# A change to a kernel

A Trainium2 kernel in Tile. Each change is traced through the code before it is run; then its result is given, and at the end why.

## The inputs

The reference program's inputs, by name, type and shape:

~~~text
x: float32 [8, 256, 256]
ctx_1024: float32 [8, 77, 256]
fside_BxS2_0: float32 [8, 77]
mask_BxS2_bk0: bool [8, 77]
g_xattn: float32 [4]
g_ffn: float32 [4]
L0_xattn_Wq: float32 [256, 256]
L0_xattn_bq: float32 [256]
L0_xattn_Wk: float32 [256, 256]
L0_xattn_bk: float32 [256]
L0_xattn_Wv: float32 [256, 256]
L0_xattn_bv: float32 [256]
L0_ffn_gate_w: float32 [8, 256]
L0_ffn_gate_bias: float32 [8]
L0_ffn_w1: float32 [8, 256, 256]
L0_ffn_w3: float32 [8, 256, 256]
L0_ffn_w2: float32 [8, 256, 256]
L0_ffn_sw1: float32 [512, 256]
L0_ffn_sw3: float32 [512, 256]
L0_ffn_sw2: float32 [256, 512]
L1_xattn_Wq: float32 [256, 256]
L1_xattn_Wk: float32 [256, 256]
L1_xattn_Wv: float32 [256, 256]
L1_xattn_Wo: float32 [256, 256]
L1_ffn_centroids: float32 [8, 256]
L1_ffn_ln_g: float32 [8, 256]
L1_ffn_ln_b: float32 [8, 256]
L1_ffn_w1: float32 [8, 256, 1024]
L1_ffn_b1: float32 [8, 1024]
L1_ffn_w2: float32 [8, 1024, 256]
L1_ffn_b2: float32 [8, 256]
L2_xattn_ln_x_g: float32 [256]
L2_xattn_ln_x_b: float32 [256]
L2_xattn_ln_l_g: float32 [256]
L2_xattn_ln_l_b: float32 [256]
L2_xattn_q_gamma: float32 [64]
L2_xattn_k_gamma: float32 [64]
L2_xattn_W_q: float32 [256, 256]
L2_xattn_W_kv: float32 [256, 512]
L2_xattn_W_out: float32 [256, 256]
L2_xattn_b_out: float32 [256]
L2_ffn_Ws1: float32 [256, 128]
L2_ffn_Ws2: float32 [128, 256]
L2_ffn_W1: float32 [8, 256, 128]
L2_ffn_W2: float32 [8, 128, 256]
L2_ffn_Wr: float32 [256, 8]
L3_xattn_Wq: float32 [256, 256]
L3_xattn_bq: float32 [256]
L3_xattn_Wkv: float32 [256, 512]
L3_xattn_bkv: float32 [512]
L3_xattn_Wp: float32 [256, 256]
L3_xattn_bp: float32 [256]
L3_ffn_Wg: float32 [256, 8]
L3_ffn_bg: float32 [8]
L3_ffn_We: float32 [8, 256, 256]
L3_ffn_be: float32 [8, 256]
~~~

## The kernel

This version passes the check below. Parts that the changes do not touch are left out, as marked.

~~~python
from contextlib import ExitStack
import concourse.bass as bass
import concourse.tile as tile
from concourse import mybir
from concourse.masks import make_identity
from concourse._compat import with_exitstack
F32 = mybir.dt.float32
F32R = mybir.dt.float32r
BF16 = mybir.dt.bfloat16
I32 = mybir.dt.int32
AF = mybir.ActivationFunctionType
ALU = mybir.AluOpType
AX = mybir.AxisListType
P = 128
B, S, S2, D = 8, 256, 77, 256
NT = B * S // P
E = 8
EPS = 1e-5
NEG = -3.0e38
# ... lines 20 to 29 stand in the diff
    ("L0_bq", 2), ("L0_bk", 2), ("L2_xg", 2), ("L2_xb", 2), ("L2_lg", 2), ("L2_lb", 2),
    ("L3_bq", 2), ("L3_bk", 2),
):
    COLS[_name] = _n
    _n += _w
NCOLS = _n
ROWS = {}
_n = 0
for _name, _w in (
    ("g", 8), ("L0_gbias", 8), ("L3_bg", 8), ("L0_bv", 256), ("L2_bout", 256), ("L2_qg", 64),
    ("L2_kg", 64), ("L3_bv", 256), ("L3_bp", 256), ("fill", NT), ("page", 2 * E * E),
    ("first", TILES2), ("wrap", NB - 1),
):
    ROWS[_name] = (_n, _n + _w)
# ... lines 44 to 52 stand in the diff
    extra = list(extra)
    works = iter(works)
    more = True
    turn = 0
    while more or live or extra:
        if more and turn % every == 0:
            new = next(works, None)
            if new is None:
                more = False
            else:
                new = new if isinstance(new, list) else [new]
                live[:0] = new[:1]
                live += new[1:]
        turn += 1
        for w in list(live):
            if next(w, "end") == "end":
                live.remove(w)
        for w in list(extra):
            if next(w, "end") == "end":
                extra.remove(w)
def once(ready, work):
# ... lines 74 to 76 left out
def f32(ap):
    return ap.bitcast(F32)
@with_exitstack
def tile_gated_blocks(ctx: ExitStack, tc: tile.TileContext, a, out):
    nc = tc.nc
    const = ctx.enter_context(tc.tile_pool(name="const", bufs=1))
    act = ctx.enter_context(tc.tile_pool(name="act", bufs=1))
    small = ctx.enter_context(tc.tile_pool(name="small", bufs=4))
    dram = ctx.enter_context(tc.tile_pool(name="dram", bufs=1, space=bass.MemoryType.DRAM))
    ps2 = ctx.enter_context(tc.tile_pool(name="ps2", bufs=3, space=bass.MemoryType.PSUM))
    ps1 = ctx.enter_context(tc.tile_pool(name="ps1", bufs=5, space=bass.MemoryType.PSUM))
    def score_bank(name):
        return ps2.tile([P, 512], F32, tag="score", name=name)
    def one_bank(name):
        return ps1.tile([P, 512], F32, tag="one", name=name)
    def T(tag, shape, name, dt=F32):
        return act.tile(shape, dt, tag=tag, bufs=BUFS[tag], name=name)
# ... lines 94 to 98 left out
    rows = const.tile([P, NROWS], F32, tag="rows", name="rows")
# ... lines 100 to 102 left out
    def after(ins, earlier, why):
        tc.add_manual_dep(
            ins, earlier.name,
            mybir.DependencyInfo(mybir.DependencyClass.Sync, mybir.DependencyReason.DATA),
            reason=why,
        )
    def weights(src, name):
# ... lines 110 to 112 left out
    ident = const.tile([P, P], F32, tag="ident", name="ident")
    make_identity(nc, ident)
    identr = const.tile([P, P], F32R, tag="identr", name="identr")
# ... lines 116 to 122 left out
    ones = const.tile([P, P], BF16, tag="ones", name="ones")
# ... lines 124 to 141 left out
    head8 = blocks(8, 16, "head8")
    head4 = const.tile([P, 4], F32, tag="head4", name="head4")
# ... lines 144 to 147 left out
    def row(name, n=P):
        lo, hi = ROWS[name]
# ... lines 150 to 154 left out
    def lower(dst, src, high):
        nc.vector.tensor_tensor(dst, src, f32(high), ALU.subtract)
    def mm3(o, pairs, last=True):
        n = len(pairs)
        for i, ((lh, ll), (rh, rl)) in enumerate(pairs):
            nc.tensor.matmul(o, lh, rh, start=(i == 0), stop=False)
            nc.tensor.matmul(o, lh, rl, start=False, stop=False)
            nc.tensor.matmul(o, ll, rh, start=False, stop=last and i == n - 1)
# ... lines 163 to 165 left out
    def normalize(src, dst, n, name, np_=P, twice=None, by_act=True, also=None):
        mv = small.tile([P, 8, 2], F32, tag="mv", name=f"mv{name}")
        for j in range(n):
            st = small.tile([P, 6], F32, tag="st", name=f"st{name}_{j}")
# ... lines 170 to 172 left out
        last = []
# ... lines 174 to 207 left out
        xn = T(tag, [P, 2, D], f"xn_{name}_{b}")
        last = normalize(lambda j: x[2 * b + j], lambda j: xn[:, j, :], 2, f"{name}_{b}")
        return xn, last[-1]
    def transposed(src, name):
        pt = one_bank(f"pt_{name}").rearrange("p (c q) -> p c q", c=2)
# ... lines 213 to 218 left out
    def two_parts(pt, name, tags=("xTh", "xTl")):
# ... lines 220 to 225 left out
        src = a[f"wattn{layer}"]
        n = src.shape[2]
        st = weights(src.rearrange("p c n -> p (c n)"), f"wst{layer}")
# ... lines 229 to 231 left out
        if layer in (1, 3):
# ... lines 233 to 243 left out
        st = T(tags[0], shape, f"cxs_{name}")
# ... lines 245 to 251 left out
        half = B * S2 // 2
# ... lines 253 to 264 left out
    def normed_out(t, av, heads, w, gate, name):
        hd = D // heads
        avv = av[:, : heads * (hd + 1)].rearrange("p (h d) -> p h d", d=hd + 1)
        rec = small.tile([P, 16, 1], F32, tag="rec", name=f"rec_{name}_{t}")
        nc.vector.reciprocal(rec[:, :heads, :], avv[:, :, hd : hd + 1])
        o = T("o", [P, D], f"o_{name}_{t}")
        nc.vector.tensor_tensor(
            o.rearrange("p (h d) -> p h d", d=hd),
            avv[:, :, :hd],
            rec[:, :heads, :].to_broadcast([P, heads, hd]),
            ALU.mult,
        )
        yield
        po = one_bank(f"po_{name}_{t}")[:, :D].rearrange("p (c q) -> p c q", c=2)
        for c in range(2):
            nc.tensor.transpose(po[:, c, :], o[:, c * P : (c + 1) * P], ident)
        oh = T("oTh", [P, 2, P], f"oTh_{name}_{t}", F32R)
        ol = T("oTl", [P, 2, P], f"oTl_{name}_{t}", F32R)
        nc.scalar.copy(oh, po)
        lower(ol, po, oh)
        yield
        py = one_bank(f"py_{name}_{t}")
        mm3(py[:, :D], list(zip(chunks((oh, ol), 0, P), chunks(w, 768, 1024))))
        add_scaled(t, py[:, :D], gate)
    def attention0(extra):
        w = attn_weights(0)
        gate = th[:, 0:1]
# ... lines 292 to 304 left out
        done = set()
        def work(b, got):
            qT = got["q"]
            ps = one_bank(f"s_L0_{b}")
            psv = ps[:, : 2 * S2].rearrange("p (j k) -> p j k", k=S2)
# ... lines 310 to 319 left out
            first = nc.vector.tensor_reduce(m[:, :2, :], psv, AX.X, ALU.max).ins
            if not cleared:
                clear(first)
            sp = T("sp", [P, 2, S2], f"sp_L0_{b}")
# ... lines 324 to 328 left out
            pT = T("pT", [S2, 2 * P], f"pT_L0_{b}")
            nc.scalar.activation(pT, pt[:S2, : 2 * P], AF.Exp)
            yield
            for j in range(2):
                t = 2 * b + j
                av = one_bank(f"av_L0_{t}")
# ... lines 335 to 343 left out
        def prepare(b, got):
            xn, _ = norm_seq(b, "A0")
            yield
            xT = two_parts(transposed(xn, f"A0_{b}"), f"A0_{b}")
            yield
            qT = got["q"] = T("a", [P, 2, 256], f"qT_L0_{b}")
            pq = one_bank(f"pq_L0_{b}").rearrange("p (c q) -> p c q", c=2)
            for c in range(2):
                mm3(pq[:, c, :], list(zip(chunks(w, c * P, (c + 1) * P), chunks(xT, 0, 256))))
                nc.vector.tensor_scalar(qT[:, c, :], pq[:, c, :], col("L0_bq", c), None, ALU.add)
        def works():
            got = [{} for _ in range(B)]
            for n in range(B + 2):
                yield ([work(n - 2, got[n - 2])] if n > 1 else []) + (
                    [prepare(n, got[n])] if n < B else []
                )
        skewed(works(), 2, extra(done))
    def key_biases():
        src = T("b", [2, B * S2], "fside")
        nc.sync.dma_start(out=src, in_=a["fside"].partition_broadcast(2))
        kb = T("b", [2, B * S2], "kb", F32R)
        part = T("b", [2, B * S2], "fside_hi")
        nc.vector.tensor_copy(kb, src)
# ... lines 367 to 379 stand in the diff
        n = B * 8 * 34
        vp = R[:, :n].rearrange("p (b g d) -> p b g d", b=B, d=34)
        vr = R[:, n : 2 * n].rearrange("p (b h d) -> p b h d", b=B, d=17)
        nc.gpsimd.memset(R[:, :n], 0.0)
        nc.gpsimd.memset(vp[:K0, :, :, 16:17], 1.0)
        nc.gpsimd.memset(vp[K0:, :, :, 33:34], 1.0)
        mask16 = last8[: 8 * K1].unsqueeze(1).to_broadcast([8 * K1, 2, 8])
        nc.gpsimd.memset(R[:, n : 2 * n], 0.0)
        def put_keys(c, cs, pk):
            h, l = (k[:, c, cs] for k in khl)
            if kbias is None:
                nc.scalar.copy(h, pk)
                lower(l, pk, h)
            else:
                nc.scalar.activation(h, pk, AF.Identity, bias=col(kbias, c))
                nc.vector.scalar_tensor_tensor(
                    l, pk, col(kbias, c), f32(h), ALU.add, ALU.subtract
# ... lines 397 to 402 stand in the diff
            mm3(pv[:, :D], list(zip(chunks(cx, 0, P), chunks(w, 512, 768))))
            mm3(pv[: 8 * K1, D:], list(zip(chunks(cx, P, CD), chunks(w, 512, 768))))
            pvp = pv[:, :D].rearrange("p (g i d) -> p g i d", i=2, d=16)
            pvr = pv[: 8 * K1, D:].rearrange("p (h d) -> p h d", d=16)
            if vbias is None:
                for i in range(2):
                    s = slice(K0 * i, K0 * (i + 1))
                    nc.scalar.copy(vp[s, b, :, 17 * i : 17 * i + 16], pvp[s, :, i, :])
            else:
                vb = row(vbias).rearrange("p (g i d) -> p g i d", i=2, d=16)
                for i in range(2):
                    s = slice(K0 * i, K0 * (i + 1))
                    nc.vector.tensor_tensor(
                        vp[s, b, :, 17 * i : 17 * i + 16], pvp[s, :, i, :], vb[s, :, i, :], ALU.add
                    )
                nc.vector.tensor_tensor(
                    pv[: 8 * K1, D:], pv[: 8 * K1, D:], row(vbias, 8 * K1), ALU.add
                )
            nc.vector.tensor_tensor(
                vr[: 8 * K1, b, :, :16].rearrange("p (c h) d -> p c h d", c=2),
                pvr.rearrange("p (c h) d -> p c h d", c=2),
                mask16.unsqueeze(3).to_broadcast([8 * K1, 2, 8, 16]), ALU.mult,
            )
            nc.gpsimd.tensor_copy(
                vr[: 8 * K1, b, :, 16:17].rearrange("p (c h) d -> p c h d", c=2),
# ... lines 428 to 507 stand in the diff
            xn, normed[b] = norm_seq(b, f"A{layer}")
# ... lines 509 to 522 stand in the diff
            q = got["q"] = (
                T("qh", [P, 2, 256], f"qh_{L}_{b}", F32R),
                T("ql", [P, 2, 256], f"ql_{L}_{b}", F32R),
            )
            pq = one_bank(f"pq_{L}_{b}").rearrange("p (c q) -> p c q", c=2)
            for c in range(2):
                mm3(pq[:, c, :], list(zip(chunks(w, c * P, (c + 1) * P), chunks(xT, 0, 256))))
            if qbias is None:
                nc.scalar.copy(q[0], pq)
                lower(q[1], pq, q[0])
            else:
                for c in range(2):
                    nc.scalar.activation(
                        q[0][:, c, :], pq[:, c, :], AF.Identity, bias=qbias[:, c : c + 1]
                    )
                    nc.vector.scalar_tensor_tensor(
# ... lines 539 to 555 stand in the diff
            nc.gpsimd.tensor_tensor(
                ss[:np_, i : i + 16], ss[:np_, i : i + 16], half_down[:np_, :], ALU.pow
            )
    def attention2():
        w = attn_weights(2)
        gate = th[:, 2:3]
        bout = row("L2_bout")
        nc.vector.tensor_scalar(bout, bout, gate, None, ALU.mult)
# ... lines 564 to 570 stand in the diff
        vc = R[:S2, B * D : B * D + B * 260].rearrange("p (b h d) -> p b h d", b=B, d=65)
        cx = T("w", [S2, B, D], "cx")
        nc.sync.dma_start(out=cx, in_=a["ctx"])
        normalize(lambda b: cx[:, b, :], lambda b: cx[:, b, :], B, "cx", S2, by_act=False)
# ... lines 575 to 577 left out
        half = B * S2 // 2
        for c in range(2):
            for n in range(2):
                pt = one_bank(f"pt_cx_{c}_{n}")
                for i in range(4):
                    nc.tensor.transpose(
                        pt[:, i * S2 : (i + 1) * S2],
                        cx[:, 4 * n + i, c * P : (c + 1) * P],
                        ident[:S2, :S2],
                    )
                nc.scalar.activation(
                    cxT[:, c, n * half : (n + 1) * half], pt[:, :half],
                    AF.Identity, bias=col("L2_xb", c), scale=col("L2_xg", c),
                )
        nc.scalar.copy(ch, cxT)
# ... lines 593 to 615 left out
        nk = S + S2
        done = set()
        away = []
        def prepare(b, got, fetch):
            fetch(b, normed.get(b - 2))
            yield
            xn = T("xn", [P, 2, D], f"xn_A2_{b}")
# ... lines 623 to 659 left out
            nc.vector.tensor_tensor(
                qk.rearrange("p j (h d) -> p (j h) d", d=64),
                qk.rearrange("p j (h d) -> p (j h) d", d=64),
                ss.rearrange("p j h -> p (j h)").unsqueeze(2).to_broadcast([P, 16, 64]), ALU.mult,
            )
            k = qk[:, :, D:].rearrange("p j (h d) -> p j h d", d=64)
            nc.gpsimd.tensor_tensor(
                k, k, gam.unsqueeze(1).to_broadcast([P, 2, 4, 64]), ALU.mult
            )
            qs = T("b", [P, 2, 4, P], f"qs_{b}", F32R)
            kh = T("a", [P, 2, 4, P], f"kh_{b}", F32R)
            kl = T("kdl", [P, 2, 256], f"kl_{b}", F32R)
            qv = qk[:, :, :D].rearrange("p j (g i d) -> p j g i d", i=2, d=64)
            qsv = qs.rearrange("p j (g i) d -> p j g i d", i=2)
            for i in range(2):
                hi = qsv[:, :, :, i, 64 * i : 64 * i + 64]
                nc.scalar.copy(hi, qv[:, :, :, i, :])
                nc.vector.tensor_tensor(
                    qsv[:, :, :, i, 64 - 64 * i : 128 - 64 * i], qv[:, :, :, i, :], f32(hi),
                    ALU.subtract,
                )
            for i in range(2):
                nc.scalar.copy(kh[:, :, :, 64 * i : 64 * i + 64], k)
# ... lines 683 to 689 stand in the diff
                nc.scalar.copy(ckh[:, :, 64 * i : 64 * i + 64], kb)
            nc.vector.tensor_tensor(
                ckl.rearrange("p (h d) -> p h d", d=64), kb, f32(ckh[:, :, :64]), ALU.subtract
            )
            yield
            qT = T("a", [P, 4, 256], f"qT_L2_{b}", F32R)
            for g in range(2):
                pt = one_bank(f"ptq_L2_{b}_{g}").bitcast(F32R)
                for i in range(2):
                    for j in range(2):
                        nc.tensor.transpose(
                            pt[:, i * 256 + j * P : i * 256 + (j + 1) * P],
                            qs[:, j, 2 * g + i, :], identr,
                        )
                nc.scalar.copy(
# ... lines 705 to 707 left out
            kth = T("kdh", [P, 4, nk + 1], f"kth_{b}", F32R)
            ktl = T("kdl", [P, 2, nk + 1], f"ktl_{b}", F32R)
            for h in range(6):
                pt = one_bank(f"ptk_L2_{b}_{h}").bitcast(F32R)
                i = h % 2
                for j in range(2):
                    src = kh[:, j, h, :] if h < 4 else kl[:, j, i * P : (i + 1) * P]
                    nc.tensor.transpose(pt[:, j * P : (j + 1) * P], src, identr)
                src = ckh[:, h, :] if h < 4 else ckl[:, i * P : (i + 1) * P]
                nc.tensor.transpose(pt[:, S : nk + 1], src, identr[: S2 + 1, : S2 + 1])
                nc.scalar.copy(kth[:, h, :] if h < 4 else ktl[:, i, :], f32(pt[:, : nk + 1]))
            got["a"] = qT, kth, ktl, vl
# ... lines 720 to 726 stand in the diff
                    h = 2 * c + i
                    ps = score_bank(f"s_L2_{t}_{h}")
                    r = slice(64 * i, 64 * i + 64)
                    q = qT[:, h, j * P : (j + 1) * P]
                    nc.tensor.matmul(ps[:, : nk + 1], q, kth[:, h, :], start=True, stop=False)
                    nc.tensor.matmul(
                        ps[:, : nk + 1], q[r], ktl[r, c, :], start=False, stop=True
                    )
                    nc.vector.tensor_tensor(
                        ps[:, S:nk], ps[:, S:nk], away[0][:, b, :], ALU.add
                    )
                    nc.vector.tensor_reduce(m[:, h, :], ps[:, :nk], AX.X, ALU.max)
                    nc.vector.tensor_scalar(
# ... lines 740 to 746 stand in the diff
                for h in range(4):
                    nc.tensor.transpose(
# ... lines 749 to 755 stand in the diff
            av = one_bank(f"av_L2_{t}")
            for h in range(4):
# ... lines 758 to 764 stand in the diff
                    )
                if h == 1:
                    yield
            yield from normed_out(t, av, 4, w, gate, "L2")
            done.add(t)
        normed = {}
        def works(fetch):
            got = [{} for _ in range(B)]
            for n in range(B + 2):
                new = [prepare(n, got[n], fetch)] if n < B else []
                yield ([work(2 * n - 4, got[n - 2])] if n > 1 else []) + new
                yield [work(2 * n - 3, got[n - 2])] if n > 1 else []
        def run(fetch, extra):
            kept = T("sp", [P, B, S2], "kept", mybir.dt.uint8)
            nc.sync.dma_start(
                out=kept.rearrange("p b k -> p (b k)"), in_=a["mask"].partition_broadcast(P)
            )
            away.append(T("w", [P, B, S2], "away"))
            nc.vector.tensor_scalar(away[0], kept, 1.0, -NEG, ALU.subtract, ALU.mult)
            skewed(works(fetch), 2, extra(done))
        return run
    def rt(name, n=E, nt=TB, bufs=None):
        tag = "route" if n == E else "gate" if name.startswith("gate") else "route1"
        bufs = {"route": 14, "gate": 2 * NB, "route1": 10}[tag]
        return small.tile([P, nt, n], F32, tag=tag, bufs=bufs, name=name)
# ... lines 790 to 816 left out
    def two_best(s, name):
        best1, hot1 = first_best(s, f"{name}_1")
        rest = rt(f"rest_{name}", nt=s.shape[1])
# ... lines 820 to 834 left out
    class Slots:
        def __init__(self, ntiles, name):
            self.n, self.name = ntiles, name
            self.hb = small.tile([P, NT, E], BF16, tag="hb", bufs=1, name=f"hb_{name}")
            self.has = small.tile([P, NB + 1, E], F32, tag="has", bufs=1, name=f"has_{name}")
# ... lines 840 to 844 left out
            self.new = small.tile([P, NB, E], F32, tag="new", bufs=1, name=f"new_{name}")
# ... lines 846 to 938 left out
    class Places:
# ... lines 940 to 975 left out
        def gather(self, b, pos, behind):
            n = min(self.n, (b // 2 + 1) * TB * len(pos[0]) + E - 1)
            for k in range(len(pos[0])):
                for t in (2 * b, 2 * b + 1):
                    ins = nc.gpsimd.indirect_dma_start(
# ... lines 981 to 990 left out
                    if behind is not None:
                        tc.add_manual_dep(
# ... lines 993 to 996 left out
                            reason="earlier sequences come first",
                        )
        def run(self, pos, eid, srcs, work, late=False):
            def works():
                for i in range(self.n):
                    if i % 4 == 0:
                        n = min(4, self.n - i)
                        xt = self.tiles(i, n)
                        yt = T("sp", [P, 4, D], f"yt_{self.name}_{i}")
                    e = nc.sync.value_load(eid[0:1, i : i + 1], min_val=0, max_val=E - 1)
                    w = [
                        weights(src[bass.ds(e, 1), :, :].rearrange("o p f -> p (o f)"),
                                f"w{k}_{self.name}_{i}")
                        for k, src in enumerate(srcs)
                    ]
                    one = self.one(work, i, xt[:, i % 4, :], w, e, yt, i % 4, n, i - i % 4)
                    yield [iter(()), one] if late else one
            skewed(works())
            return lambda b, behind=None: self.gather(b, pos, behind)
        def one(self, work, i, xt, w, e, yt, j, n, i0):
# ... lines 1017 to 1033 left out
    def halves_of_two(name):
        both = [
# ... lines 1036 to 1040 left out
        return lambda b: both[b // 4][:, b % 4]
    def when_done(done, k):
        return lambda: all(t in done for t in range(k * TB, (k + 1) * TB))
    def gates_of(hots, scores, scale, name):
        gates = []
        for c, hot in enumerate(hots):
# ... lines 1047 to 1049 left out
            nc.vector.tensor_reduce(g, prod, AX.X, ALU.add)
            nc.vector.tensor_scalar(g, g, scale, None, ALU.mult)
            gates.append(g)
        return gates
    def routes(route, done, first=()):
        def each():
            yield from first
            for k in range(NB):
                yield from once(when_done(done, k), route(k))
        return [each()]
    def shareds(shared, got):
        for b in range(B):
# ... lines 1062 to 1078 stand in the diff
        got = [{} for _ in range(B)]
        normed = []
        def route(k):
            if not normed:
                normed.append(halves_of_two("F0"))
            xns = []
            logits = rt(f"logits0_{k}", nt=TB)
            for b in (2 * k, 2 * k + 1):
                xn = normed[0](b)
                normalize(lambda j: x[2 * b + j], lambda j: xn[:, j, :D], 2, f"F0_{b}")
                xns.append(xn)
                yield
                pt = transposed(xn, f"F0_{b}")
                xT = plain_features(pt, f"F0_{b}")
                got[b]["x"] = two_parts(pt, f"F0_{b}", ("fTh", "fTl"))
# ... lines 1094 to 1141 left out
        def extra(done):
            return routes(route, done, shared_weights()) + [shareds(shared, got)]
        def run(before):
            eid = slots.experts()
            attend = before()
            fetch = places.run(pos, eid, [a["w0"]], work)
            return lambda extra: attend(fetch, extra)
        def work(name, pt, w, e, y, gate):
            xT = plain_tokens(pt, name)
            yield
            w = w[0]
            w13 = w[:, :1024].rearrange("p (i c f) -> p i c f", i=2, c=2)
            w2 = w[:, 1024:1536].rearrange("p (f d) -> p f d", d=D)
            pu = one_bank(f"pu_{name}")
            puv = pu.rearrange("p (i f q) -> p i f q", i=2, f=2)
            for i in range(2):
                for f in range(2):
                    for dc in range(2):
                        nc.tensor.matmul(
                            puv[:, i, f, :], w13[:, i, dc, f * P : (f + 1) * P], xT[:, dc, :],
                            start=(dc == 0), stop=(dc == 1),
                        )
            h = T("oTl", [P, 2, P], f"h_{name}")
            nc.scalar.activation(h, puv[:, 0], AF.Silu)
            nc.vector.tensor_tensor(h, h, puv[:, 1], ALU.mult)
            yield
            py = one_bank(f"py_{name}")
            for f in range(2):
                nc.tensor.matmul(
                    py[:, :D], h[:, f, :], w2[:, f, :], start=(f == 0), stop=(f == 1)
                )
            nc.vector.tensor_scalar(y, py[:, :D], gate, None, ALU.mult)
# ... lines 1174 to 1190 left out
        places = Places(TILES1, "F1")
# ... lines 1192 to 1223 left out
        def extra(done):
            return routes(route, done)
# ... lines 1226 to 1267 left out
    def experts2():
# ... lines 1269 to 1279 left out
        places = Places(TILES1, "F2")
        slots = Slots(TILES1, "F2")
        pos = []
        got = [{} for _ in range(B)]
# ... lines 1284 to 1348 left out
        def extra(done):
            return routes(route, done, shared_weights()) + [shareds(shared, got)]
        def run(before):
            eid = slots.experts()
            attend = before()
            fetch = places.run(pos, eid, [a["w2"]], work)
            return lambda extra: attend(fetch, extra)
        def work(name, pt, w, e, y, gate):
            xT = plain_tokens(pt, name)
            yield
            w = w[0]
            pu = one_bank(f"pu_{name}")
            for dc in range(2):
                nc.tensor.matmul(
                    pu[:, :P], w[:, dc * P : (dc + 1) * P], xT[:, dc, :],
                    start=(dc == 0), stop=(dc == 1),
                )
            h = T("oTl", [P, P], f"h_{name}")
            square_relu(h, pu[:, :P])
            yield
            py = one_bank(f"py_{name}")
            nc.tensor.matmul(py[:, :D], h, w[:, 256:512], start=True, stop=True)
            nc.vector.tensor_scalar(y, py[:, :D], gate, None, ALU.mult)
        return extra, run
    def experts3():
        tg = th[:, 7:8]
        w3 = []
        def split_weights(c):
            wh = T("w", [P, 2048], f"w3h_{c}", F32R)
            wl = T("w", [P, 2048], f"w3l_{c}", F32R)
            for lo in (0, 1024):
                st = T("a", [P, 1024], f"w3_{c}_{lo}")
# ... lines 1381 to 1385 left out
        def work(b):
            name = f"F3_{b}"
            xn, _ = norm_seq(b, "F3", "a")
# ... lines 1389 to 1424 left out
        def extra(done):
            def pipeline():
                for c in range(2):
                    yield from split_weights(c)
                live = []
                b, turn = 0, 4
                while b < B or live:
                    if b < B and turn >= 4 and {2 * b, 2 * b + 1} <= done:
                        live.append(work(b))
                        b += 1
                        turn = 0
                    turn += 1
                    for w in list(live):
                        if next(w, "end") == "end":
                            live.remove(w)
                    yield
            return [pipeline()]
        return extra
    for t in range(2, NT):
        nc.scalar.dma_start(out=x[t], in_=x_in[t])
    gatew = const.tile([P, 4, 2, E], F32, tag="gatew", name="gatew")
    nc.scalar.dma_start(out=gatew, in_=a["gatew"])
    ebias = const.tile([E, D], F32, tag="ebias", name="ebias")
    nc.scalar.dma_start(out=ebias, in_=a["ebias"])
    scratch = [
        dram.tile([TILES2 * P, n], F32, tag=f"scratch{i}", name=f"scratch{i}")
# ... lines 1451 to 1456 stand in the diff
        cleared.append(
            nc.sync.dma_start(
                out=scratch[0].rearrange("(n p) d -> p n d", p=P),
                in_=zeros.unsqueeze(1).to_broadcast([P, TILES2, D + 1]),
# ... lines 1461 to 1466 stand in the diff
        bq = const.tile([P, 2], F32, tag="bq", name="bq3")
        bq_in = cols[:, COLS["L3_bq"] : COLS["L3_bq"] + 2]
        nc.vector.tensor_scalar(bq, bq_in, 0.25, None, ALU.mult)
        return attention16(3, th[:, 3:4], "L3_bk", "L3_bv", bq, None, bp)
    extra, run = experts0()
    attention0(extra)
    attend = run(lambda: attention16(1, th[:, 1:2], None, None, None, key_biases(), None))
    extra, run = experts1()
    attend(extra)
    attend = run(attention2)
    extra, run = experts2()
    attend(extra)
    attend = run(layer3)
    attend(experts3())
def _layout(i):
    import numpy as np
    def split(w):
        return w.reshape(-1, P, w.shape[-1]).transpose(1, 0, 2)
    def flat(*ws):
        return np.concatenate([split(w).reshape(P, -1) for w in ws], axis=1)
    def features(v):
        return v.reshape(-1, P).T
    a = {}
    a["x"] = i["x"]
    ctx = i["ctx_1024"]
# ... lines 1492 to 1499 stand in the diff
    bkv = i["L3_xattn_bkv"].reshape(16, 2, 16)
    for layer, ws in enumerate(
        (
            (i["L0_xattn_Wq"].T, i["L0_xattn_Wk"].T, i["L0_xattn_Wv"].T),
            tuple(i[f"L1_xattn_W{n}"].T for n in "qkvo"),
            (i["L2_xattn_W_q"], i["L2_xattn_W_kv"], i["L2_xattn_W_out"]),
            (
                i["L3_xattn_Wq"], kv[:, :, 0].reshape(D, D), kv[:, :, 1].reshape(D, D),
# ... lines 1508 to 1510 left out
    ):
        a[f"wattn{layer}"] = split(np.concatenate(ws, axis=1))
    a["gatew"] = np.stack(
# ... lines 1514 to 1519 left out
        axis=1,
# ... lines 1521 to 1529 left out
    a["w1"] = np.stack(
        [
            np.concatenate(
# ... lines 1533 to 1536 left out
                axis=1,
# ... lines 1538 to 1557 left out
    rows = {
# ... lines 1559 to 1568 left out
        "page": P * np.concatenate(
            [np.triu(np.ones((E, E), np.float32), 1), np.tril(np.ones((E, E), np.float32), -1)],
            axis=1,
# ... lines 1572 to 1596 left out
~~~

## The check

Each version is built for the chip and then run in the instruction-level simulator with its race detector on. The run must end, and the outputs must be finite and agree with the reference within bounds. A version can fail by a data race, a semaphore race, a deadlock, NaN or inf, wrong values, a read of memory that it has not written, or a refusal by the build. The simulator fills memory that was never written with NaN and refuses most reads of bytes that still belong to an earlier tile. Tile gives a tile its slot at its first write; tiles of one tag take their slots in the order in which the code first writes them, while other ready work may be reordered; a deadlock over slots is found when the kernel is built.

## Change 1, to the kernel above

~~~diff
--- before.py
+++ after.py
@@ -20,10 +20,12 @@
 K0 = 64
 K1 = S2 - K0
 CD = 2 * K0 + 8 * K1
+KR = 70
 TILES1 = NT + E - 1
 TILES2 = 2 * NT + E - 1
 NB = 4
 TB = NT // NB
+LEAD = 7
 COLS = {}
 _n = 0
 for _name, _w in (
@@ -44,9 +46,9 @@
     _n += _w
 NROWS = _n
 BUFS = {
-    "fTh": 2, "fTl": 2, "fx": 1, "xn": 2, "xTh": 2, "xTl": 2, "qh": 2, "ql": 2, "kdh": 2, "kdl": 2, "sp": 2, "pT": 2,
+    "fTh": 2, "fTl": 2, "fx": 1, "xn": 2, "xTh": 1, "xTl": 1, "qh": 2, "ql": 2, "kdh": 2, "kdl": 2, "sp": 2, "pT": 2,
     "a": 2, "b": 3, "w": 4, "wah": 1, "wal": 1, "R": 1, "o": 2, "oTh": 2, "oTl": 2,
-    "kb": 2,
+    "kb": 2, "QS": 2,
 }
 def skewed(works, every=1, extra=()):
     live = []
@@ -367,13 +369,11 @@
         nc.vector.tensor_scalar(part, f32(kb), ident[:2, 0:1], None, ALU.mult)
         nc.vector.tensor_tensor(src, src, f32(kb), ALU.subtract)
         nc.vector.scalar_tensor_tensor(kb, src, ident[:2, 1:2], part, ALU.mult, ALU.add)
-        both = const.tile([2, P], F32R, tag="both", name="both")
-        nc.vector.tensor_copy(both, ones[:2])
-        return both, kb
+        return kb
     def attention16(layer, gate, kbias, vbias, qbias, key_bias, out_bias):
         L = f"L{layer}"
         w = attn_weights(layer)
-        R = T("R", [P, 6144], f"R_{L}")
+        R = T("R", [P, 4352], f"R_{L}")
         khl = [
             T("b", [P, 2, B * S2], f"k{i}_{L}", F32R) for i in range(2)
         ]
@@ -397,6 +397,31 @@
                 )
         tags = ("pT", "sp", "kdh")
         context_keys(w, tags, put_keys, L)
+        stored = []
+        for part, k in enumerate(khl):
+            for i in range(4):
+                for r in range(2):
+                    lo = 32 * part + 16 * r
+                    src = f32(k[32 * i + 16 * r : 32 * i + 16 * r + 16])
+                    dst = keys[0][lo : lo + 16, 2 * i : 2 * i + 2, :, r, :]
+                    stored.append(
+                        nc.sync.dma_start(
+                            out=dst.rearrange("p c b k -> p (c b) k"), in_=src.rearrange("p c (b k) -> p (c b) k", k=S2)
+                        ).ins
+                    )
+        if key_bias is not None:
+            rows_ = keys[0][64:66]
+            src = f32(key_bias).rearrange("p (b k) -> p b k", k=S2)
+            two = [nc.sync.dma_start(out=rows_[:, 0, :, r, :], in_=src).ins for r in range(2)]
+            rows_ = rows_.rearrange("p u b r k -> p u (b r k)")
+            rest = nc.sync.dma_start(
+                out=rows_[:, 1:, :], in_=rows_[:, 0:1, :].to_broadcast([2, 7, B * 2 * S2])
+            ).ins
+            stored += two + [rest]
+        for i, ins in enumerate(stored[:16]):
+            if i:
+                tc.declare_no_dep(ins, group=f"stored_{L}", reason="places differ")
+            tc.add_to_no_dep_group(f"stored_{L}", ins)
         for b in range(B):
             cx = context_parts(a["ctxd"][b], [P, 2, CD], tags, f"{L}_{b}")
             pv = one_bank(f"pv_{L}_{b}")
@@ -428,80 +453,102 @@
                 mask16.unsqueeze(3),
             )
         done = set()
-        def block_keys(b):
-            kd = []
-            for tag, k in zip(("kdh", "kdl"), khl):
-                d = T(tag, [P, 2, 4, S2], f"{tag}_{L}_{b}", F32R)
-                nc.gpsimd.tensor_tensor(
-                    d,
-                    f32(k[:, :, b * S2 : (b + 1) * S2]).unsqueeze(2).to_broadcast([P, 2, 4, S2]),
-                    head4.unsqueeze(1).unsqueeze(3).to_broadcast([P, 2, 4, S2]),
-                    ALU.mult,
-                )
-                kd.append(d.rearrange("p c h k -> p c (h k)"))
-            return kd
-        def work(t, got):
-            q, kd = got["q"], got["kd"]
-            b, j = t // 2, t % 2
-            sp = T("sp", [P, 16 * S2], f"sp_{L}_{t}")
-            first = sp[:, : 16 * K0].rearrange("p (h k) -> p h k", k=K0)
-            last = sp[:, 16 * K0 :].rearrange("p (h k) -> p h k", k=K1)
-            m = small.tile([P, 16, 1], F32, tag="m", name=f"m_{L}_{t}")
+        ones_row = const.tile([2, 256], F32R, tag="one", name=f"one{layer}")
+        nc.vector.tensor_scalar(
+            ones_row, rows[:2, :256], 0.0, 0.0 if key_bias is None else 1.0, ALU.mult, ALU.add
+        )
+        def work(b, got):
+            qh, ql = got["q"]
+            qs, ks, kl = got["s"]
+            m = small.tile([P, 2, 2, 8], F32, tag="m2", bufs=2, name=f"m_{L}_{b}")
+            mm = small.tile([P, 2, 2, 16], F32R, tag="mm", bufs=2, name=f"mm_{L}_{b}")
+            n = 96 if key_bias is None else 98
+            for j in range(2):
+                for u0 in (0, 3, 6):
+                    nu = min(3, 8 - u0)
+                    ps = score_bank(f"s_{L}_{b}_{j}_{u0}")[:, : nu * 2 * S2]
+                    for u in range(nu):
+                        nc.tensor.matmul(
+                            ps[:, u * 2 * S2 : (u + 1) * 2 * S2],
+                            qs[:n, u0 + u, j * P : (j + 1) * P],
+                            ks[:n, u0 + u, :],
+                            start=True, stop=True,
+                        )
+                    nc.vector.tensor_reduce(
+                        m[:, j, :, u0 : u0 + nu].rearrange("p r u -> p u r"),
+                        ps.rearrange("p (u r k) -> p u r k", r=2, k=S2), AX.X, ALU.max,
+                    )
+                yield
+            mv = m.rearrange("p j r u -> p j (r u)")
+            nc.vector.tensor_copy(mm[:, :, 0, :], mv)
+            lower(mm[:, :, 1, :], mv, mm[:, :, 0, :])
+            yield
+            pm = one_bank(f"pm_{L}_{b}").bitcast(F32R)
+            for j in range(2):
+                nc.tensor.transpose(
+                    pm[:32, j * P : (j + 1) * P], mm[:, j].rearrange("p i h -> p (i h)"), identr
+                )
+            mT = T("kb", [32, 256], f"mT_{L}_{b}", F32R)
+            nc.scalar.copy(mT, f32(pm[:32, :256]))
+            nc.scalar.dma_start(out=f32(qs[98:102]), in_=f32(mT))
+            yield
+            pl = T("sp", [8 * K1, 2, 256], f"pl_{L}_{b}")
+            ps = score_bank(f"sl_{L}_{b}")
             for c in range(2):
-                for h in range(2):
-                    ps = score_bank(f"s_{L}_{t}_{c}_{h}")[:, : 4 * S2]
-                    r = slice(h * 64, (h + 1) * 64)
-                    mm3(
-                        ps,
-                        [(tuple(p[r, c, j * P : (j + 1) * P] for p in q),
-                          tuple(k[r, c, :] for k in kd))],
-                        last=key_bias is None,
-                    )
-                    if key_bias is not None:
-                        nc.tensor.matmul(ps, key_bias[0], got["kb"], start=False, stop=True)
-                    psv = ps.rearrange("p (h k) -> p h k", k=S2)
-                    hs = slice(8 * c + 4 * h, 8 * c + 4 * h + 4)
-                    nc.vector.tensor_reduce(m[:, hs, :], psv, AX.X, ALU.max)
-                    nc.vector.tensor_tensor(
-                        first[:, hs, :], psv[:, :, :K0], m[:, hs, :].to_broadcast([P, 4, K0]),
-                        ALU.subtract,
-                    )
-                    nc.vector.tensor_tensor(
-                        last[:, hs, :], psv[:, :, K0:], m[:, hs, :].to_broadcast([P, 4, K1]),
-                        ALU.subtract,
-                    )
+                p = ps[: 8 * K1, 256 * c : 256 * (c + 1)]
+                nc.tensor.matmul(p, kl[:, 0, c, :], qh[:, c, :], start=True, stop=False)
+                nc.tensor.matmul(p, kl[:, 0, c, :], ql[:, c, :], start=False, stop=False)
+                nc.tensor.matmul(p, kl[:, 1, c, :], qh[:, c, :], start=False, stop=False)
+                if key_bias is not None:
+                    nc.tensor.matmul(p, got["kb"], ones_row, start=False, stop=False)
+                nc.tensor.matmul(p, less[:, c, :], mT, start=False, stop=True)
+            nc.scalar.activation(pl.rearrange("p c q -> p (c q)"), ps[: 8 * K1, :], AF.Exp)
+            yield
+            av = [one_bank(f"av_{L}_{2 * b + j}") for j in range(2)]
+            for half in range(2):
+                pT = T("pT", [P, 4, 256], f"pT_{L}_{b}_{half}")
+                for i in range(2):
+                    u0 = 4 * half + 2 * i
+                    ps = score_bank(f"st_{L}_{b}_{u0}")
+                    for u in range(2):
+                        nc.tensor.matmul(
+                            ps[:, 256 * u : 256 * (u + 1)], ks[: KR + 32, u0 + u, K1 : K1 + P],
+                            qs[: KR + 32, u0 + u, :], start=True, stop=True,
+                        )
+                    nc.scalar.activation(
+                        pT[:, 2 * i : 2 * i + 2, :].rearrange("p u q -> p (u q)"), ps, AF.Exp
+                    )
+                if half == 0:
+                    for j in range(2):
+                        for c in range(2):
+                            nc.tensor.matmul(
+                                av[j][:, 136 * c : 136 * (c + 1)],
+                                pl[:, c, j * P : (j + 1) * P],
+                                vr[: 8 * K1, b, 8 * c : 8 * c + 8, :].rearrange("p h d -> p (h d)"),
+                                start=True, stop=True,
+                            )
                 yield
-            pT = T("pT", [P, 10, P], f"pT_{L}_{t}")
-            for g in range(3):
-                n = 4 if g < 2 else 2
-                k = P if g < 2 else 8 * K1
-                pt = one_bank(f"spt_{L}_{t}_{g}")
-                for i in range(n):
-                    lo = 512 * g + i * k
-                    nc.tensor.transpose(pt[:k, i * P : (i + 1) * P], sp[:, lo : lo + k], ident)
-                nc.scalar.activation(
-                    pT[:k, 4 * g : 4 * g + n, :].rearrange("p h q -> p (h q)"),
-                    pt[:k, : n * P], AF.Exp,
-                )
-                if g != 1:
+                for j in range(2):
+                    for i in range(4):
+                        u = 4 * half + i
+                        g = 4 * (u % 2) + u // 2
+                        nc.tensor.matmul(
+                            av[j][:, 34 * g : 34 * (g + 1)], pT[:, i, j * P : (j + 1) * P],
+                            vp[:, b, g, :], start=False, stop=True, skip_group_check=True,
+                        )
+                if half == 0:
                     yield
-            av = one_bank(f"av_{L}_{t}")
-            for c in range(2):
-                nc.tensor.matmul(
-                    av[:, 136 * c : 136 * (c + 1)],
-                    pT[: 8 * K1, 8 + c, :],
-                    vr[: 8 * K1, b, 8 * c : 8 * c + 8, :].rearrange("p h d -> p (h d)"),
-                    start=True, stop=True,
-                )
-                for g in range(4 * c, 4 * c + 4):
-                    nc.tensor.matmul(
-                        av[:, 34 * g : 34 * (g + 1)], pT[:, g, :], vp[:, b, g, :],
-                        start=False, stop=True, skip_group_check=True,
-                    )
-                if c == 0:
-                    yield
-            yield from normed_out(t, av, 16, w, gate, L)
-            done.add(t)
+            yield
+            outs = [normed_out(2 * b + j, av[j], 16, w, gate, L) for j in range(2)]
+            for o in outs:
+                next(o)
+            yield
+            for o in outs:
+                next(o)
+            yield
+            for j, o in enumerate(outs):
+                next(o, None)
+                done.add(2 * b + j)
         def prepare(b, got, fetch):
             fetch(b, normed.get(b - 2))
             yield
@@ -509,14 +556,6 @@
             if out_bias is not None:
                 for t in (2 * b, 2 * b + 1):
                     nc.gpsimd.tensor_tensor(x[t], x[t], out_bias, ALU.add)
-            got["kd"] = block_keys(b)
-            if key_bias is not None:
-                kb = got["kb"] = T("kb", [2, 4 * S2], f"kb_{L}_{b}", F32R)
-                nc.gpsimd.tensor_copy(
-                    kb.rearrange("p (h k) -> p h k", k=S2),
-                    f32(key_bias[1][:, b * S2 : (b + 1) * S2]).unsqueeze(1)
-                    .to_broadcast([2, 4, S2]),
-                )
             yield
             xT = two_parts(transposed(xn, f"A{layer}_{b}"), f"A{layer}_{b}")
             yield
@@ -539,17 +578,62 @@
                         q[1][:, c, :], pq[:, c, :], qbias[:, c : c + 1], f32(q[0][:, c, :]),
                         ALU.add, ALU.subtract,
                     )
+            kept = dram.tile([4, 2, 32, 2, 256], F32, tag=f"q{b}", name=f"qd_{L}_{b}")
+            for part in range(2):
+                nc.sync.dma_start(
+                    out=kept.rearrange("i k r c n -> k i r c n")[1 - part], in_=f32(q[part])
+                )
+            yield
+            qs = T("QS", [KR + 32, 8, 256], f"qs_{L}_{b}", F32R)
+            ks = T("kdh", [KR + 32, 8, 2 * S2], f"ks_{L}_{b}", F32R)
+            for dst, src in (((32, 32 + KR), (0, KR)), ((0, 32), (0, 32))):
+                ins = nc.sync.dma_start(
+                    out=f32(ks[dst[0] : dst[1]]),
+                    in_=keys[0][src[0] : src[1], :, b].rearrange("p u r k -> p u (r k)"),
+                ).ins
+                for w_ in stored:
+                    after(ins, w_, "all keys are stored")
+            qd = kept.rearrange("i k r c n -> (k r) i c n")
+            qv = f32(qs).rearrange("p (i c) n -> p i c n", c=2)
+            nc.sync.dma_start(out=qv[:64], in_=qd)
+            nc.sync.dma_start(out=qv[64:96], in_=qd[32:])
+            nc.sync.dma_start(
+                out=f32(qs[96:98]), in_=f32(ones_row).unsqueeze(1).to_broadcast([2, 8, 256])
+            )
+            kl = T("kdl", [P, 2, 2, 8 * K1], f"kl_{L}_{b}", F32R)
+            if key_bias is not None:
+                kb = got["kb"] = small.tile(
+                    [2, 8 * K1], F32R, tag="kbl", bufs=2, name=f"kb_{L}_{b}"
+                )
+            for r in range(2):
+                lasts = slice(b * S2 + K0 * r, b * S2 + K0 * r + K1)
+                for part, k in enumerate(khl):
+                    nc.gpsimd.tensor_tensor(
+                        kl[:, part].rearrange("p c (i r k) -> p c i r k", r=2, k=K1)[:, :, :, r],
+                        f32(k[:, :, lasts]).unsqueeze(2).to_broadcast([P, 2, 4, K1]),
+                        head8.rearrange("p (i r) -> p i r", r=2)[:, :, r].unsqueeze(1)
+                        .unsqueeze(3).to_broadcast([P, 2, 4, K1]), ALU.mult,
+                    )
+                if key_bias is not None:
+                    nc.gpsimd.tensor_copy(
+                        kb.rearrange("p (i r k) -> p i r k", r=2, k=K1)[:, :, r],
+                        f32(key_bias[:, lasts]).unsqueeze(1).to_broadcast([2, 4, K1]),
+                    )
+            got["s"] = qs, ks, kl
         normed = {}
         def works(fetch):
             got = [{} for _ in range(B)]
-            yield [prepare(0, got[0], fetch)]
-            yield []
-            for b in range(B):
-                yield [work(2 * b, got[b])] + [
-                    prepare(b + 1, g, fetch) for g in got[b + 1 : b + 2]
-                ]
-                yield [work(2 * b + 1, got[b])]
-        return lambda fetch, extra: skewed(works(fetch), 2, extra(done))
+            for r in range(LEAD + 4 * B):
+                n = r - LEAD
+                new = []
+                if n >= 0 and n % 4 == 0:
+                    new.append(work(n // 4, got[n // 4]))
+                else:
+                    new.append(iter(()))
+                if r % 4 == 0 and r // 4 < B:
+                    new.append(prepare(r // 4, got[r // 4], fetch))
+                yield new
+        return lambda fetch, extra: skewed(works(fetch), 1, extra(done))
     def rms_scales(ss, np_, n):
         nc.gpsimd.tensor_scalar(ss[:np_, :n], ss[:np_, :n], 1.0 / 64.0, 1e-16, ALU.mult, ALU.max)
         for i in range(0, n, 16):
@@ -564,7 +648,7 @@
         gam = const.tile([P, 1, 64], F32, tag="gam", name="gam")
         nc.vector.tensor_tensor(gam[:, 0, :], row("L2_qg"), row("L2_kg"), ALU.mult)
         nc.vector.tensor_scalar(gam, gam, 0.125, None, ALU.mult)
-        R = T("R", [P, 6144], "R_L2")
+        R = T("R", [P, 4352], "R_L2")
         kcz = R[: S2 + 1, : B * D].rearrange("p (b d) -> p b d", b=B)
         nc.gpsimd.memset(kcz[64:], 0.0)
         kc = kcz[:S2]
@@ -683,7 +767,7 @@
             nc.vector.tensor_tensor(
                 kl.rearrange("p j (h d) -> p j h d", d=64), k, f32(kh[:, :, :, :64]), ALU.subtract
             )
-            ckh = T("oTh", [S2 + 1, 4, P], f"ckh_{b}", F32R)
+            ckh = T("sp", [S2 + 1, 4, P], f"ckh_{b}", F32R)
             ckl = T("oTl", [S2 + 1, 256], f"ckl_{b}", F32R)
             kb = kcz[:, b, :].rearrange("p (h d) -> p h d", d=64)
             for i in range(2):
@@ -720,7 +804,7 @@
         def work(t, got):
             qT, kth, ktl, vl = got["a"]
             b, j = t // 2, t % 2
-            sp = T("sp", [P, 4, nk], f"sp_L2_{t}")
+            sp = T("QS", [P, 4, nk], f"sp_L2_{t}")
             m = small.tile([P, 16, 1], F32, tag="m", name=f"m_L2_{t}")
             for c in range(2):
                 for i in range(2):
@@ -740,7 +824,7 @@
                         sp[:, h, :], ps[:, :nk], m[:, h, :], None, ALU.subtract
                     )
                 yield
-            pT = T("pT", [P, 3, 4, P], f"pT_L2_{t}")
+            pTs = [T("pT", [P, 2, 4, P], f"pT_L2_{t}"), T("sp", [S2, 1, 4, P], f"pTc_L2_{t}")]
             parts = ((0, P), (P, P), (S, S2))
             for ck, (k0, kn) in enumerate(parts):
                 pt = one_bank(f"spt_L2_{t}_{ck}")
@@ -749,7 +833,7 @@
                         pt[:kn, h * P : (h + 1) * P], sp[:, h, k0 : k0 + kn], ident
                     )
                 nc.scalar.activation(
-                    pT[:kn, ck].rearrange("p h q -> p (h q)"), pt[:kn, :], AF.Exp
+                    pTs[ck // 2][:kn, ck % 2].rearrange("p h q -> p (h q)"), pt[:kn, :], AF.Exp
                 )
                 if ck:
                     yield
@@ -758,7 +842,7 @@
                 for ck, (k0, kn) in enumerate(parts):
                     nc.tensor.matmul(
                         av[:, h * 65 : (h + 1) * 65],
-                        pT[:kn, ck, h, :],
+                        pTs[ck // 2][:kn, ck % 2, h, :],
                         vc[:, b, h, :] if ck == 2 else vl[:, ck, h, :],
                         start=(ck == 0),
                         stop=(ck == 2),
@@ -1062,17 +1146,21 @@
             yield from once(lambda: "x" in got[b], shared(b))
     def experts0():
         tg = th[:, 4:5]
-        ws = T("R", [P, 6144], "w0s", F32R)
-        wsh, wsl = ws[:, :3072], ws[:, 3072:]
+        ws = (T("R", [P, 4096], "w0s", F32R), T("QS", [P, 2048], "w0sl", F32R))
+        wsh = ws[0][:, :3072]
         def shared_weights():
             for lo, hi in ((0, 2048), (2048, 3072)):
                 st = weights(a["w0s"][:, lo:hi], f"w0s_{lo}")
                 nc.scalar.copy(wsh[:, lo:hi], st[:, : hi - lo])
-                lower(wsl[:, lo:hi], st[:, : hi - lo], wsh[:, lo:hi])
+                lower(
+                    ws[0][:, 3072:] if lo else ws[1], st[:, : hi - lo], wsh[:, lo:hi]
+                )
                 yield
-        def part(lo, hi, c):
-            return [p[:, lo:hi].rearrange("p (c f) -> p c f", c=c) for p in (wsh, wsl)]
-        w1, w3, w2 = part(0, 1024, 2), part(1024, 2048, 2), part(2048, 3072, 4)
+        def part(h, l, c):
+            return [p.rearrange("p (c f) -> p c f", c=c) for p in (h, l)]
+        w1 = part(wsh[:, :1024], ws[1][:, :1024], 2)
+        w3 = part(wsh[:, 1024:2048], ws[1][:, 1024:], 2)
+        w2 = part(wsh[:, 2048:], ws[0][:, 3072:], 4)
         places = Places(TILES2, "F0")
         slots = Slots(TILES2, "F0")
         pos = []
@@ -1451,6 +1539,11 @@
         for i, n in enumerate((D + 1, D))
     ]
     cleared = []
+    keys = []
+    less = const.tile([32, 2, 8 * K1], F32R, tag="less", name="less")
+    raw = T("kb", [32, 2, 8 * K1], "less_raw")
+    nc.scalar.dma_start(out=raw, in_=a["less"])
+    nc.vector.tensor_copy(less, raw)
     def clear(first):
         zeros = T("kb", [P, D + 1], "zeros")
         nc.gpsimd.memset(zeros, 0.0)
@@ -1461,6 +1554,17 @@
             ).ins
         )
         after(cleared[0], first, "not before the weights and the context")
+        keys.append(dram.tile([KR, 8, B, 2, S2], F32, tag="keys", name="keys"))
+        ins = nc.sync.dma_start(
+            out=keys[0][:64].rearrange("p u b r k -> p (u b) (r k)"),
+            in_=zeros[:64, : 2 * S2].unsqueeze(1).to_broadcast([64, 8 * B, 2 * S2]),
+        ).ins
+        after(ins, first, "not before the weights and the context")
+        ins = nc.sync.dma_start(
+            out=keys[0][66:].rearrange("p u b r k -> p (u b) (r k)"),
+            in_=a["heads"].unsqueeze(1).to_broadcast([4, 8 * B, 2 * S2]),
+        ).ins
+        after(ins, first, "not before the weights and the context")
     def layer3():
         bp = row("L3_bp")
         nc.vector.tensor_scalar(bp, bp, th[:, 3:4], None, ALU.mult)
@@ -1492,8 +1596,18 @@
     a["ctx"] = ctx.transpose(1, 0, 2)
     a["ctxT"] = split(ctx.reshape(B * S2, D).T)
     cT = ctx.transpose(0, 2, 1)
-    cT = np.concatenate([cT[:, :, :K0]] * 2 + [cT[:, :, K0:]] * 8, axis=2)
+    cT = np.concatenate(
+        [cT[:, :, K1:], cT[:, :, :K0]] + [cT[:, :, :K1], cT[:, :, K0:]] * 4, axis=2
+    )
     a["ctxd"] = np.stack([split(c) for c in cT])
+    heads = np.zeros((2, 2, 2, S2), np.float32)
+    less = np.zeros((2, 2, 8, 2, 8, K1), np.float32)
+    for r in range(2):
+        heads[:, r, r] = -1.0
+        for u in range(8):
+            less[:, r, u, u % 2, 2 * (u // 2) + r] = -1.0
+    a["heads"] = heads.reshape(4, 2 * S2)
+    a["less"] = less.reshape(32, 2, 8 * K1)
     a["mask"] = i["mask_BxS2_bk0"].reshape(-1)
     a["fside"] = i["fside_BxS2_0"].reshape(-1)
     kv = i["L3_xattn_Wkv"].reshape(D, 16, 2, 16)
~~~

### Trace

**Step 1. Hunks in order.**
- Constants: `KR = 70`, `LEAD = 7`.
- `BUFS`: `xTh`, `xTl` go to 1; new tag `QS` with 2.
- `key_biases` returns only `kb`; `R` shrinks to 4352 columns.
- After `context_keys`: keys stored to DRAM `keys`, with a no-dependence group over 16 DMAs.
- `block_keys` and the per-tile `work(t)` go; a per-sequence `work(b)` computes maxima, transposed scores and `av` in a new matmul order.
- `prepare` stores q in `kept` and loads `qs`, `ks`; it builds `kl` and `kbl`.
- The schedule changes to `LEAD + 4 * B` turns.
- Layer 2: `ckh` moves to `sp`, `sp` to `QS`, and `pT` is split in two.
- `experts0`: the low weight parts go to `QS` and the tail of `R`.
- `less`, `keys` clearing and heads; `_layout` reorders the context and adds `heads`, `less`.

**Step 2. Sizes and slots.** `R`: n = 8·8·34 = 2176, and 2n = 4352, which fits. Layer 2 uses 2048 + 2080 = 4128. `w0s` uses 3072 + 1024 = 4096. `QS` grows by 2·8192 bytes. `R` gives back 7168, `xTh` and `xTl` about 4096, `pT` about 2400, with more from `sp` and `oTh`. Net growth is small.

**Step 3. Is every row of `keys` written before `ks` reads it?** Rows 0 to 63 are zeroed from `zeros[:64, : 2 * S2]` (154 of 257 columns), and rows 66 to 69 come from `a["heads"]`. In layer 1 rows 64 and 65 come from `two` and `rest`. The loop fills rows `32 * part + 16 * r`, u = 2i + c, half r. Every load calls `after(ins, w_, ...)` for all of `stored`. In layer 3 rows 64 and 65 hold layer 1's finite bias, and `ones_row` is 0.0 there. Closed. The grouped 16 DMAs differ in part, i or r, so their destinations are disjoint.

**Step 4. Do the contraction rows agree?** `kept[1 - part]` puts ql at k = 0 and qh at k = 1. So `qs` holds ql in rows 0–31, qh in 32–63 and 64–95, ones in 96–97 and maxima in 98–101. `ks` holds kh, kh, kl, bias and heads in the same rows. The sum is ql·kh + qh·kh + qh·kl + bias − max. In `mT` row 16i + 8r + u reshapes to partition 2i + r, column block u; `heads[:, r, r] = -1.0` matches. The store has [4, 8, 256] against [32, 256], equal element counts; the Trainium skill does not say whether the builder wants equal shapes.

**Step 5. Do key positions agree with values?** `ks[..., K1 : K1 + P]` is columns 13–140: keys 13–76 for r = 0, then 0–63 for r = 1. `_layout` gives `cT[:, :, K1:], cT[:, :, :K0]`. The remaining keys are 0–12 and 64–76, as `lasts` takes them, and the context repeats them four times. With `less` set at u % 2 and 2(u // 2) + r, the `pl` rows match `kl`. Indices hold.

**Step 6. Is a `got["s"]` read before it is set?** `prepare(b)` starts at turn 4b and sets it on its fifth resume, turn 4b + 4. `work(b)` starts at 4b + 7. For b = 0, 3 and 7 that is 4/7, 16/19 and 32/35. Closed by `LEAD = 7`.

**Step 7. Can `QS` slots deadlock?** `qs(b + 2)` is traced at turn 4b + 12; `qs(b)` is last read in `work(b)`'s eighth step, turn 4b + 14. The loads wait for a release that needs score banks, `pT` and `pl` of sequence b, none of which needs `qs(b + 2)`. The load can be held while that work goes on. For the `one` tag, two `av` tiles of b and two of b + 1 meet at turn 4b + 16, four of five, and `work(b)` evacuates its pair then. No cycle shows.

**Step 8. Score banks.** Three u blocks give 3·154 = 462 of 512 columns, each a single `start=True, stop=True` matmul that is never added to later. The `sl` bank finishes c = 0 before c = 1 starts. Both are sound.

**Step 9. Does `av` still accumulate?** The lines in half 0 are `for c in range(2):` with `av[j][:, 136 * c : 136 * (c + 1)]` and `start=True, stop=True`. `av[j]` is one [P, 512] F32 tile, one bank. For j = 0: c = 0 writes columns 0–135 and sets their bits. Next c = 1 writes 136–271 with `start=True`. The Trainium skill's PSUM page states that such a first matmul clears the written-bits of the whole 2 KiB bank on the quadrants written, not just its own columns. All four quadrants are written, so columns 0–135 keep data but lose their bits.

Then come the `vp` matmuls with `start=False`. u = 0 gives g = 0, columns 0–33: bits are clear, so the result overwrites. u = 1 gives g = 4, columns 136–169: bits are set, so it adds. u = 2 gives g = 1 (34–67), overwritten; u = 3 gives g = 5, added. In half 1, u = 4 and 6 give g = 2 and 3, overwritten; u = 5 and 7 are added. Each g occurs once.

So heads 0–7 lose the `pl`·`vr` product over 13 of 77 keys, in numerator and in the ones column alike. The removed code finished g = 0..3 before starting c = 1. `skip_group_check=True` stands on the later matmuls and does not restore a bit.

**Step 10. What kind of failure is it?** The denominator at columns 16 and 33 of each g still sums 64 exponentials, normally positive, so `reciprocal` stays finite. The attention output is a softmax over 64 keys instead of 77 for half the heads, in layers 1 and 3, for every b and j. No access is unordered: the PE writes land in issue order.

**Step 11. Remaining places.** Layer 2's split is consistent: `pTs[ck // 2][:kn, ck % 2]` uses entry 0 of the second tile for ck = 2. `w2`'s low part is `ws[0][:, 3072:]`, 1024 columns, written when lo = 2048; `w1` and `w3` use `ws[1]`. These hold.

**Step 12. Weighing.** The certain fault is step 9: c = 1's start clears c = 0's bits before the g < 4 accumulations. It raises no error and shows only against the reference. The reshaping DMAs are a lesser, unproven build risk. The forecast is finite but wrong outputs; the remaining doubt is the size of the error after the gate.

Verdict before the run: it gives wrong values (chance of passing: 14 in 100).

### Result

The version produced NaN or inf.

~~~text
NonfiniteError: rec_L3_0_12296 has 16 nonfinite elements, 0.048828125%
~~~

## Trying a fix

Step 9 found it. Of [P, D] = 32768 elements, 16 are one head of one query: `rec_L3_0` turned a zero denominator into inf. Step 10 wrongly kept it finite: with the `pl` keys lost, the maximum can be among them, and all 64 remaining exponentials can underflow.

~~~diff
--- before.py
+++ after.py
@@ -526,5 +526,5 @@
                                 pl[:, c, j * P : (j + 1) * P],
                                 vr[: 8 * K1, b, 8 * c : 8 * c + 8, :].rearrange("p h d -> p (h d)"),
-                                start=True, stop=True,
+                                start=(c == 0), stop=True, skip_group_check=True,
                             )
                 yield
~~~

Only c = 0 now clears the bank's bits. The c = 1 matmul finds columns 136 to 271 clear, overwrites them and sets their bits, so every `vp` matmul adds to its `pl` product. The mark on the c = 1 matmul is the one the `vp` matmuls already carry for this bank, and no space changes. The run stopped in layer 3, so a later fault, in layer 3's remainder or in the comparison, may still show. Chance of passing: 82 in 100.

The patched version passed the check.

The pass confirms that the second start was the fault. The patch cures it, and gives up nothing of the change: c = 1 relies on following c = 0 in the queue and carries `skip_group_check=True`, as the `vp` matmuls do. That the 16 elements are one head of one query is an inference from the counts. That the denominator was exactly zero and that the maximum lay among the lost keys are not shown directly: the message reports only nonfinite elements. The patched version was not run on a chip.

## Why change 1 failed

The PSUM page of the Trainium skill gives the rule: a matmul with `start=True` clears the written-bits of its whole 2 KiB bank on the quadrants it writes, so of two groups open there only the first issued may start. The removed code finished g = 4c to 4c + 3 before the next c started. By that page's measurements a chip would be harmed too (not run).

The trace in hindsight. Step 9 reached the cause; step 10 misjudged its effect. It called the sum of 64 exponentials "normally positive, so `reciprocal` stays finite", which assumed, unchecked, that one of those keys lies near the maximum.

The printed code gives no such assurance. `nc.vector.tensor_reduce` takes `m` over all k of `S2`, and that maximum is subtracted inside the score matmul. Only the key that attains it guarantees a term near 1. Step 12 carried the error on: its "shows only against the reference" and its forecast of finite outputs are false here, since the run failed on nonfinite elements of `rec_L3_0`. The size of the scores is not printed, so that inf was possible rather than certain from the code.

The clearing order, columns, heads and 13 lost keys hold on a recount. The doubt about the reshaping DMAs in steps 4 and 12 is not borne out: the build went through, and the patched version passed with those lines unchanged.

To carry over. When a change reorders matmuls so that one column range of a PSUM bank is started while another range in the same quadrants still has matmuls to add, check which written-bits that start clears. If the lost part feeds a softmax denominator, check whether the key that attained the subtracted maximum can be among the lost ones.
